# A change to a kernel

A Trainium2 kernel in raw Bass. Each change is traced through the code before it is run; then its result is given, and at the end why.

## The inputs

From the reference program:

~~~python
kernel_name = 'mk_xattn_ffn_d4_seqx_r8_612d60'
~~~

The reference program's inputs, by name, type and shape:

~~~text
x: float32 [8, 128, 128]
ctx_1024: float32 [8, 128, 128]
L0_xattn_wq_w: float32 [128, 128]
L0_xattn_wq_b: float32 [128]
L0_xattn_wk_w: float32 [128, 128]
L0_xattn_wk_b: float32 [128]
L0_xattn_wv_w: float32 [128, 128]
L0_xattn_wv_b: float32 [128]
L0_xattn_wo_w: float32 [128, 128]
L0_xattn_wo_b: float32 [128]
L0_ffn_Wg: float32 [128, 8]
L0_ffn_gamma: float32 [8, 128]
L0_ffn_beta: float32 [8, 128]
L0_ffn_W1: float32 [8, 128, 512]
L0_ffn_b1: float32 [8, 512]
L0_ffn_W2: float32 [8, 512, 128]
L0_ffn_b2: float32 [8, 128]
L1_xattn_Wk: float32 [128, 128]
L1_xattn_bk: float32 [128]
L1_xattn_Wv: float32 [128, 128]
L1_xattn_bv: float32 [128]
L1_xattn_Wq: float32 [16, 128, 128]
L1_xattn_bq: float32 [16, 128]
L1_xattn_Wo: float32 [2048, 128]
L1_xattn_bo: float32 [128]
L1_xattn_Wg: float32 [128, 512]
L1_xattn_bg: float32 [512]
L1_xattn_Wl: float32 [128, 512]
L1_xattn_bl: float32 [512]
L1_xattn_Wm: float32 [512, 128]
L1_xattn_bm: float32 [128]
L1_xattn_g1: float32 [128]
L1_xattn_b1: float32 [128]
L1_xattn_g2: float32 [128]
L1_xattn_b2: float32 [128]
L1_ffn_Wg: float32 [128, 16]
L1_ffn_bg: float32 [16]
L1_ffn_bias: float32 [16]
L1_ffn_W1: float32 [16, 128, 256]
L1_ffn_b1: float32 [16, 256]
L1_ffn_W2: float32 [16, 256, 128]
L1_ffn_b2: float32 [16, 128]
L2_xattn_Wq: float32 [128, 128]
L2_xattn_bq: float32 [128]
L2_xattn_Wk: float32 [128, 128]
L2_xattn_bk: float32 [128]
L2_xattn_Wv: float32 [128, 128]
L2_xattn_bv: float32 [128]
L2_xattn_Wo: float32 [128, 128]
L2_xattn_bo: float32 [128]
L2_ffn_router_w: float32 [8, 128]
L2_ffn_w_gate: float32 [8, 128, 512]
L2_ffn_w_up: float32 [8, 128, 512]
L2_ffn_w_down: float32 [8, 512, 128]
L3_xattn_w_sim: float32 [384]
L3_xattn_b_sim: float32 [1]
L3_xattn_W_qv: float32 [512, 128]
L3_xattn_b_qv: float32 [128]
L3_ffn_router_w: float32 [8, 128]
L3_ffn_router_b: float32 [8]
L3_ffn_w1: float32 [8, 128, 512]
L3_ffn_b1: float32 [8, 512]
L3_ffn_w2: float32 [8, 512, 128]
L3_ffn_b2: float32 [8, 128]
L3_ffn_gamma: float32 [128]
L3_ffn_beta: float32 [128]
~~~

## The kernel

This version passes the check below. Parts that the changes do not touch are left out, as marked.

~~~python
import concourse.bass as bass
from concourse import mybir
from contextlib import ExitStack
NB, P, D = 8, 128, 128
T = NB * P
H = 16
DH = D // H
E0, F0 = 8, 512
E1, F1 = 16, 256
E2, F2 = 8, 512
F3 = 512
FM = 512
# ... lines 13 to 15 left out
COLS, ROWS, SQS = {}, {}, {}
def _place(table, names):
    at = 0
# ... lines 19 to 51 left out
        self.eng, self.sem, self.n = eng, sem, 0
    def one(self):
        self.n += 1
        return 1
# ... lines 56 to 60 left out
def build(nc, x_in, ctx_in, ctxT_in, cols_in, rows_in, sq_in, w0_in, w1q_in, w1o_in, w1m_in, w1_in,
# ... lines 62 to 69 left out
    with ctx:
# ... lines 71 to 75 left out
        xn = sb("xn_tok", [P, NB, D])
# ... lines 77 to 85 left out
        attT = sb("att_feat", [D, T])
# ... lines 87 to 149 left out
        UNITS = 2 * NB
# ... lines 151 to 194 left out
        def w(name, i=0, n=None):
            at, size = SQS[name]
            return sq[:, at + i:at + i + (n or size)]
        banks = [ctx.enter_context(nc.psum_tensor(f"banks{i}", [P, 2, 512], F32)) for i in range(4)]
        bank = [banks[i // 2][:, i % 2, :] for i in range(8)]
        def b4(i):
            return bank[i][:, :].rearrange("p (a b) -> p a b", a=4)
# ... lines 202 to 217 left out
        dve_steps = sem("dve_steps")
# ... lines 219 to 222 left out
        norm_tok_ready = sem("norm_tok_ready")
# ... lines 224 to 235 left out
        exps_done = [sem("exps_done_plain"), sem("exps_done_pruned")]
# ... lines 237 to 244 left out
        out_copied = [sem("out_copied_plain"), sem("out_copied_pruned")]
# ... lines 246 to 250 left out
        y_attn_done = sem("y_attn_done")
# ... lines 252 to 314 left out
        x_bias_ready = sem("x_bias_ready")
# ... lines 316 to 342 left out
        class FFN:
            def __init__(self, experts, width, gated, first, bias, up_bias):
                self.E, self.FC, self.gated = experts, width // P, gated
                self.first, self.bias, self.up_bias = first, bias, up_bias
# ... lines 347 to 354 left out
                return (2 if self.gated else 1) * self.FC * P
            def columns(self):
                return self.in_columns() + self.FC * D
# ... lines 358 to 364 stand in the diff
                return 6 + n % 2 if self.gated else 4 + n
        ffn0 = FFN(E0, F0, False, ACT.Relu, "b1_0", None)
        mlp1 = FFN(1, FM, True, ACT.Relu, "bg1", "bl1")
        class Experts(FFN):
            def __init__(self, experts, width, gated, first, bias, before, cw_rows):
                super().__init__(experts, width, gated, first, bias, None)
# ... lines 371 to 377 left out
                self.totals = {"hidden": self.steps * self.FC * (2 if gated else 1),
                               "first": (self.steps if gated else self.plain) * self.FC,
# ... lines 380 to 398 left out
            def first_count(self, step, fc):
                return self.at["first"] + step * self.FC + fc + 1
# ... lines 401 to 425 left out
        cw_rows2 = nc.dram_tensor("cw_rows2", [E2, T], F32).ap()
        ffn1 = Experts(E1, F1, False, ACT.Relu, "b1_1", None, cw_rows1)
        ffn2 = Experts(E2, F2, True, ACT.Silu, None, ffn1, cw_rows2)
        ffn3 = FFN(1, F3, False, ACT.Relu, "b1_3", None)
        def halves(eng, order, f, close, between={}, before_last=None, after_first=None):
            groups, iterations = (2, 1) if f.E == 1 else (4, f.E // 2)
            last = order[-1][0]
# ... lines 433 to 450 left out
        def _(sp):
            sp.dma_start(x[:, :, :], x_in).then_inc(x_loaded, 16)
            sp.dma_start(ctxT[:, :], ctxT_in).then_inc(ctx_loaded, 16)
            first = SQS["wk1"][0]
            sp.dma_start(sq[:, 0:first], sq_in[:, 0:first]).then_inc(sq_loaded, 16)
            sp.dma_start(cols[:, :], cols_in).then_inc(cols_loaded, 16)
            sp.dma_start(rows[:, :], rows_in.broadcast_to([P, ROWS["end"]])).then_inc(rows_loaded, 16)
            sp.dma_start(sq[:, first:SQS["end"]], sq_in[:, first:SQS["end"]]).then_inc(sq_rest_loaded, 16)
# ... lines 459 to 463 left out
            def load_weights(source, f, sub):
# ... lines 465 to 467 left out
                sp.dma_start(w_in[:, 0:cut], source[:, 0:cut]).then_inc(w_in_loaded, 16)
                sp.wait_ge(w_out_free[sub], 1)
                sp.sem_inc(w_out_free[sub], -1)
                sp.dma_start(w_out[:, sub, 0:end - cut], source[:, cut:end]).then_inc(w_out_loaded[sub], 16)
# ... lines 472 to 476 left out
            def load_mixed(source, f):
                cut, end = f.in_columns(), f.columns()
                def load_first(e):
                    sp.wait_ge(w_loaded_free, 1)
                    sp.sem_inc(w_loaded_free, -1)
                    sp.dma_start(w_in[:, 0:cut], source[e, :, 0:cut]).then_inc(w_in_loaded, 16)
# ... lines 483 to 507 left out
                sp.dma_start(f.cw_rows, cwT[0:f.E, :]).then_inc(cw_stored, 16)
# ... lines 509 to 535 left out
        def _(pool):
# ... lines 537 to 574 left out
            def narrow_attention(prune):
# ... lines 576 to 614 left out
                def add_bias(it, n):
                    pool.tensor_tensor(x[:, :, :], x[:, :, :], row_b("bo2" if prune else "bo0"), ALU.add)\
                        .then_inc(x_bias_ready, 1)
# ... lines 618 to 689 left out
            def mlp_rows():
                pool.wait_ge(rows_wanted, 1)
                pool.sem_inc(rows_wanted, -1)
                pool.tensor_tensor(mv[:, :, :], xm[:, :, :], row_b("bm1"), ALU.add).then_inc(rows_added, 1)
                pool.tensor_tensor(x[:, :, :], x[:, :, :], row_b("be2"), ALU.add).then_inc(rows_added, 1)
# ... lines 695 to 703 left out
            def wide_attention():
# ... lines 705 to 719 left out
                def add_row(it, n):
                    four = slice(0, 4) if n == 9 else slice(4, 8)
                    pool.tensor_tensor(xn[:, four, :], xn[:, four, :],
                                       row("bo1")[:, None, :].broadcast_to([P, 4, D]), ALU.add)\
                        .then_inc(x_bias_ready, 1)
# ... lines 725 to 778 left out
        def _(act):
# ... lines 780 to 796 left out
            def enter_halves(f, begun=False):
                def take(half):
# ... lines 799 to 801 left out
                    source = bank[f.entry_bank(half)][:, :]
                    act.activation(in_hi[:, 0, tokens], source, ACT.Copy).then_inc(st.sem, st.one())
                    act.activation(xnT[:, tokens], source, ACT.Copy).then_inc(st.sem, st.one())
# ... lines 805 to 821 left out
            def narrow_attention(prune):
                def exps(it, n):
                    act.wait_ge(neg_max_ready[prune], n + 1)
                    for i in range(8):
                        h = 8 * (n % 2) + i
                        act.activation(prob[:, n // 2 % 2, h, :], b8(n % (2 if prune else 3))[:, i, :], ACT.Exp,
                                       bias=neg_max8[:, n % 4, i:i + 1],
                                       accum_out=z[:, n // 2 % 2, h:h + 1]).then_inc(exps_done[prune], 1)
# ... lines 830 to 904 left out
            def mixed(f):
# ... lines 906 to 939 left out
                def copy_weights():
                    for half in range(2):
                        act.wait_ge(cw_turned, f.at["turned"] + half + 1)
                        act.activation(cwT[0:f.E, half * 512:(half + 1) * 512],
                                       bank[f.turned[half]][0:f.E, :], ACT.Copy).then_inc(cw_rows_ready, 1)
# ... lines 945 to 977 left out
                for half in range(2):
                    act.wait_ge(outputs_done, f.outputs_count(f.steps - 2 + half))
                    act.activation(y_feat[:, 4 * half:4 * half + 4, :], b4(f.sums[half]), ACT.Copy)\
# ... lines 981 to 996 left out
            mixed(ffn2)
            evacuate_transposed(xnT, also=[feat_ready_dve])
            for g in range(2):
                act.wait_ge(x3_neg, 1)
                act.sem_inc(x3_neg, -1)
                for i in range(4):
                    b = 4 * g + i
                    act.activation(prob[:, 0, b, :], b4(g)[:, i, :], ACT.Exp,
# ... lines 1005 to 1016 left out
        def _(pe):
            def mm(o, l, rh, start=True, stop=True, **kw):
                return pe.matmul(o, l, rh, start=start, stop=stop, **kw)
            def transpose_half(half, src, at):
                pe.wait_ge(norm_tok_ready, 1)
                pe.sem_inc(norm_tok_ready, -1)
                for i in range(4):
                    t = pe.transpose(b4(at)[:, i, :], src[:, 4 * half + i, :], ident[:, :])
                t.then_inc(transposed, 1)
# ... lines 1026 to 1028 left out
            def project(weight, src, at, halves=(0, 1), done=projected):
                for half in halves:
                    mm(bank[at + half][:, :], weight, src[:, half * 512:(half + 1) * 512])\
                        .then_inc(done, 1)
            def project_tok(weight, src, at, halves=(0, 1)):
                for b in range(4 * halves[0], 4 * halves[-1] + 4):
                    m = mm(b4(at + b // 4)[:, b % 4, :], src[:, b * P:(b + 1) * P], weight)
                    if b % 4 == 3:
                        m.then_inc(projected, 1)
            def split_products(o, left, right, start, stop):
# ... lines 1039 to 1044 stand in the diff
                slots = 2 if prune else 3
                def scores(it, n):
                    if n == 0:
# ... lines 1048 to 1051 left out
                    if n >= slots:
                        pe.wait_ge(exps_done[prune], 8 * (n - slots + 1))
# ... lines 1054 to 1056 left out
                    for left, right in ((q_b_lo, k_mask_hi), (q_b_hi, k_mask_lo), (q_b_hi, k_mask_hi)):
                        for g in range(2):
                            p = slice(32 * (2 * (n % 2) + g), 32 * (2 * (n % 2) + g) + 32)
                            m = mm(banks[n % slots][:, g, :], left[p, at, :],
                                   right[p, at, :, :].rearrange("p a b -> p (a b)"),
                                   start=left is q_b_lo, stop=right is k_mask_hi and left is q_b_hi)
                    m.then_inc(scores_done[prune], 1)
                def turn(it, n):
                    pe.wait_ge(exps_done[prune], 8 * (n + 1))
# ... lines 1066 to 1069 left out
                    for part, done in ((0, first_turned), (1, second_turned)):
                        if part == 1 and not prune and n > 0 and n % 2 == 0:
                            pe.wait_ge(out_copied[prune], n // 2)
                        elif part == 1 and n > 0:
                            pe.wait_ge(second_copied[prune], n)
                        for i in range(4):
                            t = pe.transpose(b4(6 + part)[:, i, :],
                                             prob[:, n // 2 % 2, 8 * (n % 2) + 4 * part + i, :], ident[:, :])
                        t.then_inc(done[prune], 1)
                def head_outputs(o, source, turned, at):
                    for i in range(4):
                        for j in range(4):
                            h = 4 * j + i
                            m = mm(o[32 * j:32 * j + 32, :], source[:, at, h, :], turned[:, at, h, :],
# ... lines 1084 to 1093 left out
                def column_sums(it, n):
# ... lines 1095 to 1097 left out
                    elif n % 4 == 0 and n >= 8:
                        pe.wait_ge(out_copied[prune], n // 4 - 1)
                    for i in range(8):
                        own = slice(32 * (i % 4), 32 * (i % 4) + 32)
                        m = mm(bank[4 + n // 4 % 2][own, 0:P], inverse_column(n, i),
# ... lines 1103 to 1109 left out
                def values_kept(it, n):
# ... lines 1111 to 1116 left out
                        pe.transpose(out_bank[:, at * P:at * P + P],
                                     r_wide[:, n // 4 % 2 * 2 + at, :, :].rearrange("p h d -> p (h d)"), ident[:, :])
                    for at in range(2):
# ... lines 1120 to 1141 stand in the diff
                    if n % 16 == 0:
                        pe.wait_ge(input_ready, 1)
                        pe.sem_inc(input_ready, -1)
# ... lines 1145 to 1151 left out
                def turn_state(it, n):
                    transpose_half(1, xn, 5)
# ... lines 1154 to 1160 left out
                def self_scores(it, n):
# ... lines 1162 to 1164 left out
                    for i in range(4):
                        at = 4 * (n % 2) + i
                        m = mm(bank[7][:, at:at + 1], qmk[:, n % 2, i, :], ones[:, :])
                    m.then_inc(wide_scores_done, 1)
                def scores(it, n):
                    pe.wait_ge(qh_ready, n + 1)
                    for i in range(4):
                        b = n // 16 * 4 + i
                        mm(b4(1 + n % 2)[:, i, :], qh[:, n % 2, i, :], kT[:, b * P:(b + 1) * P])
                def turn(it, n):
# ... lines 1175 to 1177 left out
                    for i in range(4):
                        t = pe.transpose(b4(3)[:, i, :], prob[:, 0, 4 * (n % 2) + i, :], ident[:, :])
                    t.then_inc(wide_probsT_done, 1)
                def values(it, n):
# ... lines 1182 to 1184 left out
                    for i in range(4):
                        m = mm(b4(4)[:, i, :], probT[:, 0, 4 * (n % 2) + i, :], iv[:, n // 16 * 4 + i, :])
                    m.then_inc(pv_done, 1)
                def turn_heads(it, n):
                    pe.wait_ge(heads_ready, 4 * (n + 1))
                    for i in range(4):
                        t = pe.transpose(b4(5)[:, i, :], heads[:, n % 2, i, :], ident[:, :])
# ... lines 1192 to 1206 left out
                def turn_sums(it, n):
                    pe.wait_ge(y_copied, 1 + n // 16)
                    for i in range(4):
                        t = pe.transpose(b4(3)[:, i, :], y_wide[:, i * P:(i + 1) * P], ident[:, :])
                    t.then_inc(y_turned, 1)
                def enter_mlp(it, n):
                    pe.wait_ge(wide_max_ready, 32)
                    transpose_half(0, iv, mlp1.entry_bank(0))
# ... lines 1215 to 1218 left out
            def route(weight, experts, src, at=7):
                for b in range(NB):
                    m = mm(bank[at][:, b * experts:(b + 1) * experts], src[:, b * P:(b + 1) * P], weight)
                m.then_inc(router_done, 1)
            def turn_weights(experts):
# ... lines 1224 to 1229 left out
                for b in range(NB):
                    t = pe.transpose(b4(4 + b // 4)[0:experts, b % 4, :], cw[:, b, 0:experts], ident[:, :])
                t.then_inc(cwT_done, 1)
            def bias_products(b2, experts):
# ... lines 1234 to 1238 left out
                for b in range(NB):
                    m = mm(b4(4 + b // 4)[:, b % 4, :], cwT[0:experts, b * P:(b + 1) * P], b2[0:experts, :])
                m.then_inc(bias_done, 1)
            def ffn(f, b2=None, source=None, router=None):
                def hidden(i, n):
                    first = isinstance(i, int) and i == 0
                    if source is not None and first and n == 0 and not f.gated:
                        transpose_half(0, source, f.entry_bank(0))
                    if source is not None and first and n == 1 and f.second_half_at() == (1, 0) and not f.gated:
                        transpose_half(1, source, f.entry_bank(1))
# ... lines 1249 to 1253 left out
                    if f is ffn0 or (isinstance(i, int) and n < 2):
                        pe.wait_ge(input_ready, 1)
                        pe.sem_inc(input_ready, -1)
# ... lines 1257 to 1264 stand in the diff
                            pe.wait_ge(h_ready, 1)
                        at_bank = f.hidden_bank(n, fc)
                        m = split_products(bank[at_bank][:, :],
# ... lines 1268 to 1277 left out
                def output(i, n):
# ... lines 1279 to 1286 left out
                    for t in range(4):
                        tokens = slice(t * P, (t + 1) * P)
                        for fc in range(f.FC):
                            m = mm(b4(f.output_bank(n))[:, t, :], hT[:, half, fc, tokens], f.w2(sub, fc),
# ... lines 1291 to 1295 left out
                def routing():
                    if source is not None:
                        pe.wait_ge(feat_ready, 2)
                        pe.sem_inc(feat_ready, -2)
                    if router is not None:
                        route(router, f.E, xnT)
                if f.gated:
                    hidden(0, 0)
                    transpose_half(1, source, f.entry_bank(1))
# ... lines 1305 to 1309 left out
                halves(pe, [(hidden, range(4), 0), (output, range(4), 1)], f, lambda: None, {0: routing},
                       (lambda: bias_products(b2, f.E)) if b2 else None,
                       (lambda: turn_weights(f.E)) if b2 else None)
                if f is not ffn0:
                    pe.wait_ge(y_free, y_banks)
                    pe.sem_inc(y_free, -y_banks)
# ... lines 1316 to 1325 stand in the diff
                    if s < 2:
                        pe.wait_ge(input_ready, 1)
# ... lines 1328 to 1335 stand in the diff
                            if s - 2 < f.plain:
                                pe.wait_ge(first_ready, f.first_count(s - 2, fc))
                            elif fc == 0:
# ... lines 1339 to 1355 left out
                def routing():
                    pe.wait_ge(feat_ready, 2)
                    pe.sem_inc(feat_ready, -2)
                    route(router, f.E, xnT, f.logits)
                def turn_weights():
# ... lines 1361 to 1364 left out
                    for half in range(2):
                        if f.gated and half == 1:
                            pe.wait_ge(outputs_read, f.read_count(0))
                        for i in range(4):
                            t = pe.transpose(b4(f.turned[half])[0:f.E, i, :], cw[:, 4 * half + i, 0:f.E],
                                             ident[:, :])
                        t.then_inc(cw_turned, 1)
                def plain_output(s):
# ... lines 1373 to 1386 left out
                    for t in range(4):
                        for fc in range(f.FC):
                            m = mm(b4(f.plain_banks[s])[:, t, :], h_full[:, f.slot(s, fc), t * P:(t + 1) * P],
                                   f.w2(sub, fc), start=(fc == 0), stop=(fc == f.FC - 1))
                    m.then_inc(outputs_done, 1)
                def output(s):
                    e, half = s // 2, s % 2
                    o, opening, last = bank[f.sums[half]][:, :], s < f.plain + 2, s >= f.steps - 2
# ... lines 1395 to 1400 left out
                    if opening and b2:
                        pe.wait_ge(b2_loaded, 32)
                        mm(o, b2[0:f.E, :], cwT[0:f.E, half * 512:(half + 1) * 512], start=True, stop=False)
                        opening = False
                    for fc in range(f.FC):
                        w2 = slice(fc * D, (fc + 1) * D)
                        pe.wait_ge(hi_ready, f.hi_count(s, fc))
                        mm(o, w2_lo[:, e % 2, w2], h_hi[:, f.slot(s, fc), :], start=opening, stop=False)
                        opening = False
                        mm(o, w2_hi[:, e % 2, w2], h_hi[:, f.slot(s, fc), :], start=False, stop=False)
                    order = range(4) if f.gated else (1, 0)
                    for fc in order:
# ... lines 1413 to 1417 left out
                        m = mm(o, w2_hi[:, e % 2, w2], h_lo[:, f.slot(s, fc), :], start=False,
                               stop=(last and fc == order[-1]))
# ... lines 1420 to 1433 left out
                for half in range(2):
                    pe.wait_ge(sums_ready, f.at["sums"] + half + 1)
                    for i in range(4):
                        t = pe.transpose(b4(half)[:, i, :], y_feat[:, 4 * half + i, :], ident[:, :])
# ... lines 1438 to 1443 left out
            transpose_tiles(xn)
            pe.wait_ge(feat_ready, 1)
            pe.sem_inc(feat_ready, -1)
# ... lines 1447 to 1453 stand in the diff
            transpose_tiles(att)
            pe.wait_ge(feat_ready, 1)
            pe.sem_inc(feat_ready, -1)
# ... lines 1457 to 1462 left out
            transpose_half(0, xn, 4)
# ... lines 1464 to 1470 left out
            mixed(ffn1, b2_1, xn, w("r1"))
            project(w("wk2"), ctxT, 2, (0, 1), keys_projected)
            project_tok(w("wv2"), ctxT, 4)
            transpose_tiles(xn)
            pe.wait_ge(feat_ready, 1)
# ... lines 1476 to 1482 stand in the diff
            pe.sem_inc(feat_ready, -1)
            pe.wait_ge(x3_sim, 1)
            pe.sem_inc(x3_sim, -1)
            for b in range(NB):
                m = mm(b4(b // 4)[:, b % 4, :], qT[:, b * P:(b + 1) * P], ctxT[:, b * P:(b + 1) * P])
                if b % 4 == 3:
                    m.then_inc(x3_sims, 1)
            for b in range(NB):
                m = mm(bank[2][:, b:b + 1], xnT[:, b * P:(b + 1) * P], col("w1s"))
            m.then_inc(x3_own, 1)
            pe.wait_ge(ctx_tok_loaded, 16)
            for g in range(2):
                pe.wait_ge(x3_prob, 1)
                pe.sem_inc(x3_prob, -1)
                for i in range(4):
                    t = pe.transpose(b4(4 + g)[:, i, :], prob[:, 0, 4 * g + i, :], ident[:, :])
# ... lines 1499 to 1502 left out
            def project_features(banks, features):
                for b in range(NB):
                    t = slice(b * P, (b + 1) * P)
                    for i in features:
                        m = mm(b4(banks + b // 4)[:, b % 4, :], feats[i][:, t], w("wqv", i * D, D),
# ... lines 1508 to 1512 left out
            for g in range(2):
                pe.wait_ge(x3_te, 1)
                pe.sem_inc(x3_te, -1)
                for i in range(4):
                    m = mm(b4(6 + g)[:, i, :], ctx_tok[:, 4 * g + i, :], probT[:, 0, 4 * g + i, :])
# ... lines 1518 to 1523 left out
            for b in range(NB):
                m = mm(bank[2][:, 16 + b:17 + b], xn[:, b, :], batt_col[:, b:b + 1])
# ... lines 1526 to 1531 left out
            ffn(ffn3, None, xn)
        @block.vector
        def _(dve):
            st = Steps(dve, dve_steps)
            def norm_stats(half, src, eps):
                batches = range(4 * half, 4 * half + 4)
                four = slice(4 * half, 4 * half + 4)
                dve.wait_ge(st.sem, st.n)
                for b in batches:
                    dve.bn_stats(stats[:, b, :], src[:, b, :]).then_inc(st.sem, st.one())
                dve.wait_ge(st.sem, st.n)
                for b in batches:
                    dve.bn_aggr(mean_var[:, b, :], stats[:, b, :]).then_inc(st.sem, st.one())
                dve.wait_ge(st.sem, st.n)
                dve.tensor_scalar(var_eps[:, four], mean_var[:, four, 1], eps, None, ALU.add)\
                    .then_inc(st.sem, st.one())
                dve.wait_ge(st.sem, st.n)
                dve.sem_inc(var_ready, 1)
            def norm_apply(half, src, dst, give=None, gamma=None, shift=None, meanwhile=None):
                batches = range(4 * half, 4 * half + 4)
                if gamma:
                    for b in batches:
                        dve.scalar_tensor_tensor(src[:, b, :], src[:, b, :], mean_var[:, b, 0:1],
                                                 row(gamma), ALU.subtract, ALU.mult)\
                            .then_inc(st.sem, st.one())
                    dve.wait_ge(st.sem, st.n)
                if meanwhile:
                    meanwhile()
                dve.wait_ge(rstd_ready, 1)
                dve.sem_inc(rstd_ready, -1)
                for b in batches:
                    if gamma:
                        dve.scalar_tensor_tensor(dst[:, b, :], src[:, b, :], rstd[:, b:b + 1], shift(b),
                                                 ALU.mult, ALU.add).then_inc(st.sem, st.one())
                    else:
                        dve.tensor_scalar(dst[:, b, :], src[:, b, :], mean_var[:, b, 0:1], rstd[:, b:b + 1],
                                          ALU.subtract, ALU.mult).then_inc(st.sem, st.one())
                dve.wait_ge(st.sem, st.n)
                if give:
                    dve.sem_inc(give, 1)
            def norm_half(half, src, dst, eps, *args):
                norm_stats(half, src, eps)
                norm_apply(half, src, dst, *args)
            def norm_x():
                for half in range(2):
                    norm_stats(half, x, 1e-5)
                for half in range(2):
                    norm_apply(half, x, xn, norm_tok_ready)
            def next_norm():
                norm_half(0, x, xn, 1e-5, norm_tok_ready)
            def add_row_to_x(name):
                dve.tensor_tensor(x[:, :, :], x[:, :, :], row_b(name), ALU.add).then_inc(st.sem, st.one())
# ... lines 1584 to 1586 left out
            def copy_queries(prune, half):
                dve.wait_ge(projected, 1)
                dve.sem_inc(projected, -1)
                dve.tensor_scalar(qT[:, half * 512:(half + 1) * 512], bank[6 + half][:, :],
                                  col("bq2" if prune else "bq0"), SC0, ALU.add, ALU.mult)\
                    .then_inc(queries_ready, 1)
            def split_keys(prune):
                for half in range(2):
                    tokens = slice(half * 512, (half + 1) * 512)
                    dve.wait_ge(keys_rounded, 2 * prune + half + 1)
                    dve.scalar_tensor_tensor(in_lo[:, 0, tokens], bank[2 + half][:, :],
                                             col("bk2" if prune else "bk0"), in_hi[:, 0, tokens],
                                             ALU.add, ALU.subtract).then_inc(keys_split, 1)
            def copy_values(dst, at, bias, done=None):
                for half in range(2):
                    dve.wait_ge(projected, 1)
                    dve.sem_inc(projected, -1)
                    token, count = (done, 1) if done else (st.sem, st.one())
# ... lines 1605 to 1610 stand in the diff
                    dve.tensor_reduce(neg_max8[:, n % 4, :], b8(n % (2 if prune else 3)), X_AX, ALU.max, negate=True)\
                        .then_inc(neg_max_ready[prune], 1)
                def rest_queries(it, n):
                    copy_queries(prune, 1)
                def inverse_sums(it, n):
                    if prune and n >= 4:
                        dve.wait_ge(inverse_wide_ready[prune], n - 3)
                    dve.wait_ge(exps_done[prune], 8 * (n + 1))
# ... lines 1619 to 1622 left out
                def copy_part(n, part, turned, copied):
                    dve.wait_ge(turned[prune], n + 1)
                    h = 8 * (n % 2) + 4 * part
                    dve.tensor_copy(probT_all[n // 4 % 2 if prune else 0][:, n // 2 % 2, h:h + 4, :], b4(6 + part))\
# ... lines 1627 to 1632 left out
                def scale_out(it, n):
# ... lines 1634 to 1637 left out
                    dve.tensor_tensor(attT[:, n // 2 * P:n // 2 * P + P], out_copy[:, at, :],
                                      bank[7][:, 256:256 + P], ALU.mult).then_inc(out_copied[prune], 1)
                def scale_kept(it, n):
# ... lines 1641 to 1646 left out
                    dve.tensor_tensor(attT[:, at:at + 2 * P], both, out_bank[:, 0:256], ALU.mult)\
                        .then_inc(out_copied[prune], 1)
                def pad(it, n):
                    dve.memset(ranked[:, P:P + 8], PAD).then_inc(st.sem, st.one())
                def rank_first(it, n):
# ... lines 1652 to 1660 left out
                def rank_second(it, n):
# ... lines 1662 to 1671 left out
                    if n < UNITS - 1:
                        pad(it, n)
                def keep_values(it, n):
                    kept_at = bank[4 + n // 4 % 2][:, P:2 * P].rearrange("p (j m) -> p m j", j=4)[:, 0:8, :]
                    four = "p b (g j) c -> p (b g) j c"
                    dve.wait_ge(v_ready[prune], 2 * (n // 4) + 2)
                    dve.wait_ge(keptT_done, n // 4 + 1)
# ... lines 1679 to 1704 stand in the diff
                def queries(it, n):
                    dve.wait_ge(heads_q_done, n + 1)
                    dve.tensor_scalar(scratch[:, n % 2, :], bank[0][:, :], col("bq1", n % 16), None, ALU.add)\
                        .then_inc(qh_ready, 1)
                def state_values(it, n):
                    for half in range(2):
                        dve.wait_ge(projected, 1)
                        dve.sem_inc(projected, -1)
                        dve.tensor_tensor(mv[:, 4 * half:4 * half + 4, :], b4(4 + half),
                                          row("bv1")[:, None, :].broadcast_to([P, 4, D]), ALU.add)\
# ... lines 1715 to 1721 left out
                def maxima(it, n):
# ... lines 1723 to 1725 left out
                    dve.tensor_reduce(m, b4(1 + n % 2), X_AX, ALU.max).then_inc(st.sem, st.one())
# ... lines 1727 to 1731 left out
                    dve.scalar_tensor_tensor(self_arg[:, n % 2, :], own, SC1, neg_max[:, n % 8, :],
                                             ALU.mult, ALU.add).then_inc(wide_max_ready, 1)
                def weights(it, n):
# ... lines 1735 to 1737 left out
                    dve.tensor_tensor(total, z[:, 0, four], self_exp[:, n % 2, :], ALU.add)\
# ... lines 1739 to 1744 left out
                def heads_out(it, n):
                    dve.wait_ge(mva_ready, n + 1)
                    dve.wait_ge(pv_done, n + 1)
                    for i in range(4):
                        dve.scalar_tensor_tensor(heads[:, n % 2, i, :], b4(4)[:, i, :],
                                                 r[:, 0, 4 * (n % 4) + i:4 * (n % 4) + i + 1],
                                                 mva[:, n % 2, i, :], ALU.mult, ALU.add)\
                            .then_inc(heads_ready, 1)
                def residual(it, n):
                    four = slice(n // 16 * 4, n // 16 * 4 + 4)
                    if n == 15:
                        dve.wait_ge(x_bias_ready, 2)
                        dve.sem_inc(x_bias_ready, -2)
                    dve.wait_ge(y_turned, 1 + n // 16)
                    dve.tensor_tensor(att[:, four, :], xn[:, four, :], b4(3), ALU.add).then_inc(y_read, 1)
# ... lines 1760 to 1777 left out
                def scale(it, b):
# ... lines 1779 to 1782 left out
                    for i in (b, b + 1):
                        dve.scalar_tensor_tensor(xm[:, i, :], att[:, i, :], rstd[:, i:i + 1], row("be1"),
                                                 ALU.mult, ALU.add).then_inc(st.sem, st.one())
                    if b == 2:
                        dve.wait_ge(st.sem, st.n)
                        dve.sem_inc(norm_tok_ready, 1)
# ... lines 1789 to 1795 left out
            def route(experts, biases, give=(), at=7):
# ... lines 1797 to 1822 left out
                dve.tensor_scalar(w_a[:, :], gap_exp[:, :], 1.0, None, ALU.add).then_inc(st.sem, st.one())
# ... lines 1824 to 1853 left out
            def add_biases():
                dve.wait_ge(bias_done, 1)
                dve.sem_inc(bias_done, -1)
                for half in range(2):
                    part = x[:, 4 * half:4 * half + 4, :]
                    dve.tensor_tensor(part, part, b4(4 + half), ALU.add).then_inc(st.sem, st.one())
# ... lines 1860 to 1867 left out
            def scaled_input(e, sub):
                for half in range(2):
                    tokens = slice(half * 512, (half + 1) * 512)
                    for part in (in_hi, normed):
                        dve.tensor_scalar(part[:, sub, tokens], kT[:, tokens], col("gamma0", e),
                                          col("beta0", e), ALU.mult, ALU.add).then_inc(st.sem, st.one())
# ... lines 1874 to 1876 left out
            def ffn(f, finish, between={}, before_last=None):
# ... lines 1878 to 1885 left out
                def output(i, n):
# ... lines 1887 to 1890 left out
                    finish(2 * i + n // 2, n, b4(f.output_bank(n)))
# ... lines 1892 to 1894 left out
                if f is ffn0:
# ... lines 1896 to 1907 left out
            def combine(e, n, ps):
                for t in range(4):
                    b = 4 * (n % 2) + t
                    dve.scalar_tensor_tensor(x[:, b, :], ps[:, t, :], cw[:, b, bass.ds(e, 1)],
                                             x[:, b, :], ALU.mult, ALU.add).then_inc(st.sem, st.one())
            def mixed(f, biases):
# ... lines 1914 to 1918 left out
                def weigh(s, fc):
# ... lines 1920 to 1925 left out
                    else:
                        source = bank[f.hidden_bank(s, fc)][:, :]
# ... lines 1928 to 1930 left out
                        dve.scalar_tensor_tensor(h if fc == 0 else source, source, col(f.bias, e * f.FC + fc),
                                                 cw_wide[:, e % 2, half * 512:(half + 1) * 512],
                                                 ALU.add, ALU.mult).then_inc(weighted_ready, 1)
# ... lines 1934 to 1942 left out
                def plain_output(s):
                    dve.wait_ge(outputs_done, f.outputs_count(s))
                    combine(s // 2, s, b4(f.plain_banks[s]))
                    dve.wait_ge(st.sem, st.n)
                    dve.sem_inc(outputs_read, 1)
                st.close()
# ... lines 1949 to 1955 stand in the diff
                        for fc in range(3):
                            weigh(s, fc)
                        low_part(s, 0)
# ... lines 1959 to 1968 left out
                    if s == (1 if f.gated else 2):
                        route(f.E, biases, [cw_ready], f.logits)
                    if f.lag <= s < f.lag + f.plain:
                        plain_output(s - f.lag)
            def add_sums(half):
# ... lines 1974 to 1976 left out
                dve.tensor_tensor(x[:, f_half, :], x[:, f_half, :], b4(half), ALU.add)\
                    .then_inc(st.sem, st.one())
                dve.wait_ge(st.sem, st.n)
            def residual_into(dst):
                def finish(e, n, ps):
                    part = dst[:, 4 * n:4 * n + 4, :]
                    dve.tensor_tensor(part, part, ps, ALU.add).then_inc(st.sem, st.one())
# ... lines 1984 to 1989 left out
            dve.wait_ge(rows_loaded, 16)
            split_keys(False)
# ... lines 1992 to 1998 stand in the diff
            for half in range(2):
                norm_apply(half, xn, att, norm_tok_ready)
# ... lines 2001 to 2003 left out
            def weights0():
                route(E0, [], give=[cw_ready])
                dve.tensor_tensor(cw_sum[:, :], w_a[:, :], w_b[:, :], ALU.add).then_inc(st.sem, st.one())
                dve.wait_ge(st.sem, st.n)
                for b in range(NB):
                    dve.scalar_tensor_tensor(x[:, b, :], xn[:, b, :], cw_sum[:, b:b + 1], x[:, b, :],
                                             ALU.mult, ALU.add).then_inc(st.sem, st.one())
                dve.wait_ge(st.sem, st.n)
            def last_half():
                add_biases()
                norm_stats(0, x, 1e-5)
# ... lines 2015 to 2017 left out
            norm_apply(0, x, xn, norm_tok_ready)
            norm_stats(1, x, 1e-5)
            split_input(0)
            norm_apply(1, x, xn, norm_tok_ready)
# ... lines 2022 to 2025 left out
            def first_block_norm(gate):
                norm_stats(0, mv, 1e-6)
# ... lines 2028 to 2031 left out
                norm_apply(0, mv, x, None, "g2", x_of, gates)
                gate(1, 3)
                norm_stats(0, x, 1e-5)
                norm_apply(0, x, xn, norm_tok_ready)
# ... lines 2036 to 2039 left out
            norm_stats(1, mv, 1e-6)
            split_input(0)
            norm_apply(1, mv, x, None, "g2", x_of)
            norm_half(1, x, xn, 1e-5, norm_tok_ready)
            split_input(1)
            mixed(ffn1, ["rbg", "rbias"])
            for half in range(2):
                add_sums(half)
                norm_stats(half, x, 1e-5)
            for half in range(2):
                norm_apply(half, x, xn, norm_tok_ready)
            split_keys(True)
# ... lines 2052 to 2061 stand in the diff
            add_sums(1)
            def add_features(banks):
                dve.wait_ge(st.sem, st.n)
                for half in range(2):
# ... lines 2066 to 2068 left out
                    dve.tensor_tensor(part, part, b4(banks + half), ALU.add).then_inc(st.sem, st.one())
                    if banks == 4:
                        norm_stats(half, x, 1e-5)
            norm_half(1, x, xn, 1e-5, norm_tok_ready)
            dve.wait_ge(feat_ready_dve, 1)
            dve.sem_inc(feat_ready_dve, -1)
            dve.tensor_scalar(qT[:, :], xnT[:, :], col("w3s"), col("w2s"), ALU.mult, ALU.add)\
# ... lines 2076 to 2079 left out
            for g in range(2):
# ... lines 2081 to 2083 left out
                dve.tensor_reduce(m_sim[:, four], b4(g), X_AX, ALU.max).then_inc(st.sem, st.one())
# ... lines 2085 to 2100 left out
            dve.tensor_tensor(m_sim[:, :], m_sim[:, :], bank[2][:, 0:NB], ALU.add)\
                .then_inc(st.sem, st.one())
            dve.wait_ge(st.sem, st.n)
            dve.tensor_scalar(m_sim[:, :], m_sim[:, :], row("bsim"), None, ALU.add)\
# ... lines 2105 to 2115 left out
            for g in range(2):
                dve.wait_ge(x3_t, 1)
                dve.sem_inc(x3_t, -1)
                dve.tensor_copy(probT[:, 0, 4 * g:4 * g + 4, :], b4(4 + g)).then_inc(st.sem, st.one())
# ... lines 2120 to 2155 left out
            dve.tensor_tensor(mv[:, :, :], xn[:, :, :], row_b("b2_3"), ALU.add).then_inc(st.sem, st.one())
# ... lines 2157 to 2214 left out
~~~

## The check

Each version is built for the chip and then run in the instruction-level simulator with its race detector on. The run must end, and the outputs must be finite and agree with the reference within bounds. A version can fail by a data race, a semaphore race, a deadlock, NaN or inf, wrong values, a read of memory that it has not written, or a refusal by the build. The simulator fills memory that was never written with NaN and refuses most reads of bytes that still belong to an earlier tile. The race detector takes semaphore waits and drains, with what follows from them, as order. Queue order serves between TensorE's matmuls and transposes, except in the row-tile case below; on another engine it does not order a compute instruction's write after an earlier compute instruction's read, whatever the distance. It also counts as data races, when nothing orders them, two engines on one PSUM bank and 32-partition quadrant, reads included; two matmuls from different row tiles of one tiling mode into one bank and quadrant; and two Pool instructions in which different Q7 cores both read or both write the same 16 partitions, the cores being counted from each operand's start partition. A wait on an engine's compute instruction covers its earlier compute instructions. Most reads of SBUF or PSUM bytes last written under another tensor's name are refused, padding included.

## Change 1, to the kernel above

~~~diff
--- before.py
+++ after.py
@@ -358,7 +358,7 @@
             def hidden_bank(self, n, k):
                 return k % 3 if self.gated else (self.FC * n + k) % 4
             def second_half_at(self):
-                return (0, 2) if self.FC == 4 and self.E > 1 else (1, 0)
+                return (1, 0)
             def entry_bank(self, half):
                 return 7 if self.gated and self.E == 1 else self.output_bank(half)
             def output_bank(self, n):
@@ -1039,6 +1039,12 @@
                 mm(o, left(LOW), right(HIGH), start=start, stop=False)
                 mm(o, left(HIGH), right(LOW), start=False, stop=False)
                 return mm(o, left(HIGH), right(HIGH), start=False, stop=stop)
+            def attention_output(prune, weight, half, at):
+                pe.wait_ge(out_copied[prune], (2 if prune else 4) * (half + 1))
+                for i in range(4):
+                    b = 4 * half + i
+                    m = mm(b4(at)[:, i, :], attT[:, b * P:(b + 1) * P], weight)
+                m.then_inc(y_attn_done, 1)
             def narrow_attention(prune):
                 def rest_queries(it, n):
                     project(w("wq2" if prune else "wq0"), xnT, 6, (1,))
@@ -1120,22 +1126,20 @@
                         m = head_outputs(out_bank[:, 256 + at * P:256 + at * P + P], v_kept,
                                          probT_all[n // 4 % 2], at)
                     m.then_inc(out_done[prune], 1)
+                def first_output(it, n):
+                    pe.wait_ge(exps_done[prune], 8 * 15)
+                    attention_output(prune, w("wo2"), 0, 0)
                 last = range(3, UNITS, 4)
                 if prune:
                     pipelined(pe, [(scores, range(UNITS), 0), (rest_queries, (0,), 0),
                                    (turn_kept, last, 4), (turn, range(UNITS), 2),
-                                   (column_sums, range(UNITS), 2), (values_kept, last, 5)],
+                                   (column_sums, range(UNITS), 2), (first_output, (0,), 17),
+                                   (values_kept, last, 5)],
                               UNITS, 1, lambda: None)
                 else:
                     pipelined(pe, [(scores, range(UNITS), 0), (rest_queries, (0,), 0),
                                    (values, range(1, UNITS, 2), 3), (turn, range(UNITS), 2)],
                               UNITS, 1, lambda: None)
-            def attention_output(prune, weight):
-                pe.wait_ge(out_copied[prune], 4 if prune else 8)
-                for b in range(NB):
-                    m = mm(b4(4 + b // 4)[:, b % 4, :], attT[:, b * P:(b + 1) * P], weight)
-                    if b % 4 == 3:
-                        m.then_inc(y_attn_done, 1)
             def wide_attention():
                 def queries(it, n):
                     h, tokens = n % 16, slice(n // 16 * 512, n // 16 * 512 + 512)
@@ -1257,8 +1261,6 @@
                     at = sub if f is ffn0 else 0
                     tokens = slice(half * 512, (half + 1) * 512)
                     for fc in range(f.FC):
-                        if source is not None and first and (n, fc) == (0, 2) == f.second_half_at():
-                            transpose_half(1, source, f.entry_bank(1))
                         if f.FC == 4 and begun and not f.gated:
                             pe.wait_ge(h_ready, fc + 1)
                         elif f.gated and fc == 3:
@@ -1316,10 +1318,10 @@
             def mixed(f, b2, source, router):
                 def hidden(s):
                     sub, half = s // 2 % 2, s % 2
-                    if s == 0:
-                        transpose_half(0, source, f.output_bank(0))
-                    if s == 1 and f.FC == 2:
-                        transpose_half(1, source, f.output_bank(1))
+                    if s == 0 and not f.gated:
+                        transpose_half(0, source, f.entry_bank(0))
+                    if s == 1:
+                        transpose_half(1, source, f.entry_bank(1))
                     if half == 0:
                         pe.wait_ge(w_in_ready[sub], 1)
                         pe.sem_inc(w_in_ready[sub], -1)
@@ -1328,8 +1330,6 @@
                         pe.sem_inc(input_ready, -1)
                     tokens = slice(half * 512, (half + 1) * 512)
                     for fc in range(f.FC):
-                        if s == 0 and f.FC == 4 and fc == 2:
-                            transpose_half(1, source, f.output_bank(1))
                         if f.gated and s * f.FC + fc >= 2:
                             pe.wait_ge(first_ready, f.first_count(*divmod(s * f.FC + fc - 2, f.FC)))
                         elif not f.gated and s >= 2:
@@ -1447,7 +1447,8 @@
             project(w("wq0"), xnT, 6, (0,))
             project_tok(w("wv0"), ctxT, 4)
             narrow_attention(False)
-            attention_output(False, w("wo0"))
+            attention_output(False, w("wo0"), 0, 4)
+            attention_output(False, w("wo0"), 1, 5)
             transpose_tiles(xn)
             pe.wait_ge(feat_ready, 1)
             pe.sem_inc(feat_ready, -1)
@@ -1476,7 +1477,8 @@
             pe.sem_inc(feat_ready, -1)
             project(w("wq2"), xnT, 6, (0,))
             narrow_attention(True)
-            attention_output(True, w("wo2"))
+            transpose_half(0, xn, ffn2.entry_bank(0))
+            attention_output(True, w("wo2"), 1, 7)
             mixed(ffn2, None, xn, w("r2"))
             transpose_tiles(xn)
             pe.wait_ge(feat_ready, 1)
@@ -1605,6 +1607,15 @@
                     dve.tensor_tensor(dst[:, 4 * half:4 * half + 4, :], b4(at + half),
                                       row(bias)[:, None, :].broadcast_to([P, 4, D]), ALU.add)\
                         .then_inc(token, count)
+            def attention_output(half, at):
+                if half == 0:
+                    dve.wait_ge(x_bias_ready, 1)
+                    dve.sem_inc(x_bias_ready, -1)
+                dve.wait_ge(y_attn_done, 1)
+                dve.sem_inc(y_attn_done, -1)
+                part = x[:, 4 * half:4 * half + 4, :]
+                dve.tensor_tensor(part, part, b4(at), ALU.add).then_inc(st.sem, st.one())
+                norm_stats(half, x, 1e-5)
             def narrow_attention(prune):
                 def maxima(it, n):
                     dve.wait_ge(scores_done[prune], n + 1)
@@ -1679,26 +1690,21 @@
                     dve.tensor_tensor(v_kept[:, :, :, :].rearrange(four, j=4), v_wide[:, :, :, :].rearrange(four, j=4),
                                       kept_at[:, :, :, None].broadcast_to([P, 8, 4, 32]),
                                       ALU.mult).then_inc(v_kept_ready, 1)
+                def first_output(it, n):
+                    attention_output(0, 0)
+                    norm_apply(0, x, xn, norm_tok_ready)
                 st.close()
                 last = range(3, UNITS, 4)
                 if prune:
                     pipelined(dve, [(pad, (0,), 0), (inverse_sums, range(UNITS), 2), (maxima, range(UNITS), 0),
                                     (rest_queries, (0,), 0), (copy_second, range(UNITS), 2),
-                                    (keep_values, last, 4), (scale_kept, last, 5), (rank_first, last, 2),
+                                    (keep_values, last, 4), (first_output, (0,), 19), (scale_kept, last, 5),
+                                    (rank_first, last, 2),
                                     (rank_second, last, 3)], UNITS, 1, st.close)
                 else:
                     pipelined(dve, [(inverse_sums, range(UNITS), 2), (maxima, range(UNITS), 0),
                                     (rest_queries, (0,), 0), (scale_out, range(1, UNITS, 2), 3),
                                     (copy_both, range(UNITS), 2)], UNITS, 1, st.close)
-            def attention_output():
-                dve.wait_ge(x_bias_ready, 1)
-                dve.sem_inc(x_bias_ready, -1)
-                for half in range(2):
-                    dve.wait_ge(y_attn_done, 1)
-                    dve.sem_inc(y_attn_done, -1)
-                    part = x[:, 4 * half:4 * half + 4, :]
-                    dve.tensor_tensor(part, part, b4(4 + half), ALU.add).then_inc(st.sem, st.one())
-                    norm_stats(half, x, 1e-5)
             def mlp_norm(half, *args):
                 norm_half(half, att, xm, 1e-6, norm_tok_ready, "g1", lambda b: row("be1"), *args)
             def wide_attention():
@@ -1949,7 +1955,7 @@
                 for s in range(f.steps + 1):
                     if f.gated and s < f.plain:
                         for fc in range(4):
-                            if (s, fc) == (0, 2):
+                            if (s, fc) == f.second_half_at():
                                 split_input(1)
                             gate(s, fc)
                     elif f.gated and s < f.steps:
@@ -1992,7 +1998,8 @@
             copy_queries(False, 0)
             copy_values(iv, 4, "bv0", values_copied)
             narrow_attention(False)
-            attention_output()
+            attention_output(0, 4)
+            attention_output(1, 5)
             for half in range(2):
                 norm_apply(half, x, xn, norm_tok_ready)
                 norm_stats(half, xn, 1e-6)
@@ -2052,10 +2059,9 @@
             copy_values(iv, 4, "bv2", values_copied)
             copy_queries(True, 0)
             narrow_attention(True)
-            attention_output()
-            for half in range(2):
-                norm_apply(half, x, xn, norm_tok_ready)
             split_input(0)
+            attention_output(1, 7)
+            norm_apply(1, x, xn, norm_tok_ready)
             mixed(ffn2, [])
             add_sums(0)
             next_norm()
~~~

### Trace

1. The hunks in order:
 - `second_half_at`: always `(1, 0)`. This changes FC=4, E>1, so `ffn0` and `ffn2`.
 - PE `attention_output`: per half, with a bank argument; waits `out_copied`, increments `y_attn_done`.
 - PE `first_output`: new, pruned pass, lag 17, bank 0, reads `attT` blocks 0..3.
 - PE `ffn.hidden`: the (0, 2) transpose is gone.
 - PE `mixed.hidden`: half 0 transposed here only for ungated f; half 1 at s == 1 for all.
 - PE main: plain outputs to banks 4 and 5; pruned pass transposes `xn` half 0, then puts half 1 in bank 7.
 - DVE `attention_output(half, at)`, and `first_output` at lag 19 with a `norm_apply(0)`.
 - DVE `mixed`: `split_input(1)` at `second_half_at()`.
 - DVE main: `split_input(0)` now precedes `attention_output(1, 7)`.

2. Plain pass, PE. `out_copied[0]` gets one increment per odd n from `scale_out`, which writes `attT` block n // 2. Half 0 waits for 4: n = 1, 3, 5, 7, blocks 0..3. Half 1 waits for 8: blocks 4..7. Counts and bytes agree.

3. Is bank 4 free at half 0, since the wait fell from 8 to 4? Plain scores use `banks[n % 3]`, so banks 4 and 5 hold units 2, 5, 8, 11, 14. The call follows `narrow_attention(False)` on PE, where `turn(15)` waits `exps_done` >= 8 * 16. All exps, and through `neg_max_ready` all `maxima` reads, are finished. Turned tiles use banks 6 and 7. DVE reading bank 4 while PE fills bank 5 is two banks. Closed.

4. Pruned `first_output`, PE. If a stage with lag L runs unit n at trip n + L (the body of `pipelined` is left out), it runs at trip 17, after `column_sums(15)`. It waits `out_copied` >= 2. `scale_kept` is at lag 5: n = 3, 7, 11, 15 at trips 8, 12, 16, 20, each writing two `attT` blocks. Two increments cover blocks 0..3; later ones write blocks 4..7, disjoint from the read. DVE reaches n = 7 at trip 12 and needs PE only up to that trip, so the wait cannot hold.

5. Bank 0 at that moment: pruned scores use `banks[n % 2]`; unit 14 is the last in banks 0 and 1, unit 15 lies in 2 and 3. `pe.wait_ge(exps_done[prune], 8 * 15)` covers unit 14's ACT reads, and its DVE reduction came before them through `neg_max_ready`. That line closes the new PSUM write. The operands are 128 x 128 in SBUF, the output a quarter bank each, `start=True` by default: legal.

6. DVE `first_output` at trip 19 stands after `keep_values(15)` (15 + 4 = 19) and before `scale_kept(15)`. It waits `x_bias_ready`, `y_attn_done` and then `rstd_ready`. Could another engine be stuck behind `scale_kept(15)`? PE `values_kept(15)` at trip 20 needs `v_kept_ready`, given just before by `keep_values(15)`. `rank_second(15)` was at trip 18. Nothing printed other than the half 1 output needs `out_copied` = 4. No cycle.

7. Who turns `var_ready` into `rstd_ready` is left out. The old order was two `norm_stats`, then two `norm_apply`; now rstd(0) is used, then `split_input(0)`, then stats(1). If ACT made both rstd halves before taking the first transposed half, `split_input(0)` would wait for ACT and ACT for DVE. The printed code already has `norm_stats(1, x, 1e-5)`, `split_input(0)`, `norm_apply(1, ...)` and per-half `norm_half`, so the producer works half by half. The printed lines do not tell whether it is Pool or ACT. This stays an open risk without a printed failing line.

8. `x` and `xn` bytes: `add_bias` adds to all of `x` before `x_bias_ready`, so the wait at half 0 serves both halves. `norm_apply(0)` writes `xn[:, 0:4]`; the earlier transposes of `xn` preceded `projected`, which DVE has consumed. `st.sem` waits stand between the sum, `bn_stats` and the apply. No printed reader of `xn` lies in the pruned loop.

9. PE `transpose_half(0, xn, ffn2.entry_bank(0))`: `ffn2` is gated with E = 8, so `output_bank(0)` gives 6. Bank 6 last held `turn(15)` part 0; its copy into `probT_all` feeds `values_kept(15)`, earlier on PE. The wait inside `values_kept` is left out, but `head_outputs` there needs those bytes. `norm_tok_ready` comes at trip 19, so PE passes.

10. `attention_output(True, ..., 1, 7)` waits `out_copied` >= 4. Bank 7's last reader is `copy_second(15)`, on DVE at trip 17, before `scale_kept(15)`; a wait on an engine's compute instruction covers its earlier compute instructions. DVE then reads bank 7, waits on its steps in `norm_stats`, applies and gives `norm_tok_ready`. PE's half 1 transpose into `entry_bank(1)` = 7 waits for that, so the DVE read precedes the overwrite.

11. Semaphores taken by one: the second `y_attn_done` increment follows `out_copied` = 4, after DVE's first decrement. The second `norm_tok_ready` follows `split_input(0)`, which depends on PE having taken the first. Neither count reaches 2, and no wait has two candidate increments.

12. `mixed(ffn2)`: hidden(0) now runs fc 0..3 before half 1 is transposed. fc 2 waits `first_count(0, 0)`, fc 3 `first_count(0, 1)`; these depend on half 0 only. At s = 1 PE transposes, then waits `input_ready`. DVE does gates (0, 0)..(0, 3), then `split_input(1)` before gate (1, 0), provided `f.plain` > 1; its value is left out. Even if ACT took half 1 at (0, 2), PE would still reach s = 1, since fc 2 and 3 need only (0, 0) and (0, 1).

13. Does PE `routing`, which waits `feat_ready` 2, come at s = 0? Its call is left out. DVE routes `ffn2` at s = 1 after that step's gates, which suits a call after hidden(1). A call after hidden(0) would hang, but no printed line shows one.

14. `ffn1` (FC 2) keeps `entry_bank` 4 and 5 and s == 1. `mlp1` and `ffn3` already returned `(1, 0)`. `ffn0` matters only if called with a source; its entry is printed as `transpose_tiles(att)` followed by other lines, and `scaled_input` feeds it, so no half transpose is lost.

15. Every printed new access has an order. The riskiest is the bank 0 write during the pruned loop, closed by `exps_done` >= 8 * 15. The remaining doubt is a hang through unseen ACT order or the `routing` position. The forecast is a pass.

Verdict before the run: it passes the check (chance of passing: 76 in 100).

### Result

The version passed the check. It also gave the right result on a Trainium2 chip.

## Why change 1 passed

A near version failed with a data race:

~~~text
PsumBankConflict: PSUM bank conflict (core 0): PE WRITE(banks2) and the earlier DVE READ(banks2) both use PSUM bank 5, partitions 0-31, and nothing orders them: the earlier instruction is DVE instruction #1155 and engine PE is only synchronized with DVE instructions through #1154.
Prior Instruction I-9815 : DVE TensorTensor out=[dt.float32@x_tok_set+512:[[1024, 128], [1, 512]]] in=[dt.float32@x_tok_set+512:[[1024, 128], [1, 512]], dt.float32@banks2_set+512:[[1024, 128], [1, 512]]] op=AluOpType.add  update:S[dve_steps]++1
[cut]
~~~

From that version to this one:

~~~diff
--- before.py
+++ after.py
@@ -1479,5 +1479,5 @@
             narrow_attention(True)
             transpose_half(0, xn, ffn2.entry_bank(0))
-            attention_output(True, w("wo2"), 1, 5)
+            attention_output(True, w("wo2"), 1, 7)
             mixed(ffn2, None, xn, w("r2"))
             transpose_tiles(xn)
@@ -2061,5 +2061,5 @@
             narrow_attention(True)
             split_input(0)
-            attention_output(1, 5)
+            attention_output(1, 7)
             norm_apply(1, x, xn, norm_tok_ready)
             mixed(ffn2, [])
~~~

The weakest place is half 1's sum. PE leaves it in a bank, and DVE adds it with `dve.tensor_tensor(part, part, b4(at), ALU.add)`, while PE goes straight on into `mixed(ffn2, ...)`. DVE now does that add after half 0's token and `split_input(0)`, so PE's waits for those no longer cover it. With the half 1 transpose removed from fc 2, hidden(0) runs all four fc trips, and no printed wait in them is shown to cover that add (the producer of `first_ready` is left out). PE's next wait that does cover it is in `transpose_half(1, source, f.entry_bank(1))` at `s == 1`: `pe.wait_ge(norm_tok_ready, 1)`. `norm_apply(1, ...)` gives that token after the add.

In bank 7 the first overwrite visible in the printed lines is this same transpose, since `entry_bank(1)` is `6 + n % 2` = 7.

The near version used bank 5 (`banks2`, offset 512). Its message names the DVE add on `x_tok_set+512` and a PE write, with PE synchronized only through #1154, one instruction short of #1155. The PE write therefore precedes the `s == 1` token wait. It is likely one of hidden(0)'s second gated products, whose bank lines are left out.

The deciding rule is in the message and in the Trainium skill's PSUM page: two engines on one bank and quadrant must be ordered, reads included.

The trace in hindsight. Step 10 decided it: the bank 7 read precedes the overwrite because PE's half 1 transpose waits for the token.

Step 11 is false as worded: "Neither count reaches 2". In the plain pass PE can issue both halves once `out_copied` is 8, so `y_attn_done` can reach 2 before DVE takes one. This is harmless, since one engine's ordered increments feed one-at-a-time waits.

Steps 9 and 10 name the last users of banks 6 and 7 without the left-out `out_bank`. Steps 7, 12 and 13 rest on left-out lines. Step 5 omitted bank 0's later overwrite, which PE's half 0 token wait orders after the DVE add.

The pass settles the hang doubts about `rstd_ready`, `f.plain` and `routing`.

To carry over. When a result is left in a PSUM bank for another engine and a transpose that waited for that engine moves later, list every write to the bank before the new wait. Choose a bank whose next writer stands behind that wait.
